# A change to a kernel

A Trainium2 kernel in raw Bass. Each change is traced through the code before it is run; then its result is given, and at the end why.

## The inputs

From the reference program:

~~~python
kernel_name = 'mk_decoder_postln_d2_seqx_r8_ce7ea5'
~~~

The reference program's inputs, by name, type and shape:

~~~text
x: float32 [4, 256, 256]
ctx_512: float32 [4, 256, 64]
L0_attn_Wqkv: float32 [768, 256]
L0_attn_bqkv: float32 [768]
L0_attn_Wout: float32 [256, 256]
L0_attn_bout: float32 [256]
L0_xattn_W_k: float32 [64, 64]
L0_xattn_b_k: float32 [64]
L0_xattn_ln_gamma: float32 [256]
L0_xattn_ln_beta: float32 [256]
L0_ffn_W_g: float32 [1024, 256]
L0_ffn_W_u: float32 [1024, 256]
L0_ffn_W_d: float32 [256, 1024]
L1_attn_wq: float32 [256, 2048]
L1_attn_bq: float32 [2048]
L1_attn_wkv: float32 [256, 1024]
L1_attn_bkv: float32 [1024]
L1_attn_wo: float32 [2048, 256]
L1_xattn_Wq: float32 [256, 256]
L1_xattn_Wkv_expand: float32 [512, 64]
L1_xattn_Wout: float32 [256, 256]
L1_ffn_gate_w: float32 [16, 256]
L1_ffn_expert_bias: float32 [16]
L1_ffn_w_gate: float32 [16, 128, 256]
L1_ffn_w_up: float32 [16, 128, 256]
L1_ffn_w_down: float32 [16, 256, 128]
L1_ffn_sw_gate: float32 [128, 256]
L1_ffn_sw_up: float32 [128, 256]
L1_ffn_sw_down: float32 [256, 128]
~~~

## The kernel

This version passes the check below. Parts that the changes do not touch are left out, as marked.

~~~python
from contextlib import ExitStack
import numpy as np
import concourse.bass as bass
from concourse import mybir
F32 = mybir.dt.float32
F32R = mybir.dt.float32r
BF16 = mybir.dt.bfloat16
U32 = mybir.dt.uint32
ACT = mybir.ActivationFunctionType
ALU = mybir.AluOpType
AX = mybir.AxisListType
P = 128
B, S, D = 4, 256, 256
TILES = B * S // P
C = D // P
NH, HD = 16, 16
G, QPG, DW = 4, 4, 128
L = 64
FF = 1024
E, I, TOPK = 16, 128, 4
# ... lines 21 to 27 left out
N_P, N_PT = 4, 3
N_E = 4
# ... lines 30 to 32 left out
KQ, KT = 3 * HD, 3 * HD + 1
class Steps:
    def __init__(self, sem):
        self.sem = sem
    def done(self, u):
        return u + (1 + AHEAD)
    def free(self, u, ring):
        return u + (1 + AHEAD - ring)
class BankUses:
# ... lines 42 to 44 left out
        self.of = {}
    def take(self, key):
        n = self.turn
        self.of[key] = (n, self.count[n])
        self.count[n] += 1
        self.turn = (n + 1) % 3
        return self.of[key]
def build(nc, t, stop=6):
    ctx = ExitStack()
    with ctx:
        def sb(name, shape, dt=F32):
            return ctx.enter_context(nc.sbuf_tensor(name, shape, dt))
        def sem(name):
            return ctx.enter_context(nc.semaphore(name))
        X = sb("X", [P, TILES, D])
        XT = sb("XT", [P, C, B * S])
        ident = sb("ident", [P, P])
# ... lines 62 to 77 left out
        qr = sb("qr", [P, 2, C, 2, S], F32R)
        kr = sb("kr", [P, 2, C, 2, S], F32R)
        stk = sb("stk", [P, 2, 2, 8, S], F32R)
        vn = sb("vn", [P, 2, 2, NH, 32])
        an = sb("an", [P, 2, C, S])
        pbuf = sb("pbuf", [P, 2 * N_E, 512])
# ... lines 84 to 90 stand in the diff
        nmax = sb("nmax", [P, N_P, 4])
        rsum = sb("rsum", [P, N_P, 4])
        rinv = sb("rinv", [P, N_P, 4])
# ... lines 94 to 159 left out
        stk_flat = stk[:, :, :, :, :].rearrange("p r a h s -> p (r a h s)")
# ... lines 161 to 163 left out
        wq_parts = qr[:, :, :, :, :].rearrange("p b c a s -> p (b c a s)").rearrange("p (a c n) -> p a c n", a=2, c=C)
        wk_parts = kr[:, 0, :, :, 0:P].rearrange("p c a n -> p a c n")
# ... lines 166 to 172 left out
        pT = pTT[:, 0, :]
        pO = [bank("pO0"), pTT[:, 1, :]]
        pG = [bank("pG0"), bank("pG1"), bank("pG2")]
# ... lines 176 to 182 stand in the diff
        qk_low = sem("qk_low")
        k_out = [sem(f"keys{w}_in_dram") for w in range(2)]
        q_out = [sem(f"queries{w}_in_dram") for w in range(2)]
        stacked = [[sem(f"stack{r}{half}_landed") for half in range(2)] for r in range(2)]
        m_land = [[sem(f"max{r}{half}_landed") for half in range(2)] for r in range(2)]
        passed = {e: sem("passed_" + e) for e in ("dve", "pe", "pool", "sp")}
# ... lines 189 to 199 left out
        n_turn = Steps(sem("n_turned_score_done"))
# ... lines 201 to 218 left out
        w_used = sem("group_projected")
# ... lines 220 to 250 left out
        def g_take(pe, k, n):
            pe.wait_ge(gread[n], k)
            return pG[n]
        def g_wait(eng, k, n):
            eng.wait_ge(gfull[n], k + 1)
            return pG[n]
        def g_result(eng, k, n):
            eng.wait_ge(gread[n], k + 1)
        def full(eng, *key):
            n, k = uses.of[key]
            return g_wait(eng, k, n), n
        def result(eng, *key):
            n, k = uses.of[key]
            g_result(eng, k, n)
# ... lines 265 to 267 left out
        BATCHES_AT = {0: 0, 4: B}
        def slot(b):
            return (b + 1) % 2
        def stack(which, e, rows, b, pr, cols):
            return stk[64 * e:64 * e + rows, slot(b), 0 if which == "q" else 1, pr, cols]
        S_KINDS = [(half, kind) for half in range(2) for kind in ("first", 0, 1)]
        T_KINDS = [(half, kind) for half in range(2) for kind in (0, 1, "quad")]
        def heads_of(kind):
            return range(4) if kind in ("first", "quad") else range(2 * kind, 2 * kind + 2)
        def pair_at(sub, b, j):
# ... lines 278 to 283 stand in the diff
            return ap.rearrange("p (h k) -> p h k", h=4 if kind == "first" else 2)
        FIRST_STEP = -13
        WIDE_AT = 67 + SH
# ... lines 287 to 334 left out
        def wide_full(eng, phase, g, what, m):
            n, k = wide_use(phase, g, what, m)
            return g_wait(eng, k, n), n
# ... lines 338 to 347 left out
        def _(pe):
            for st in (score, transp, pved, e_gu, n_score, n_turn, n_pv):
                pe.sem_inc(st.sem, AHEAD)
            for st in gfull:
                pe.sem_inc(st, START)
            def take(*key):
                n, k = uses.take(key)
                return g_take(pe, k, n), n
            def wide_score(u0, u, b, h0, kind):
# ... lines 357 to 366 left out
                    a = pe.matmul(v[:, h, :], qw[:, h0 + h, b * S + q0:b * S + q0 + P], kw[:, b * S:b * S + nk],
                                  start=False, stop=True, skip_group_check=True)
# ... lines 369 to 376 stand in the diff
                    if kind == "first":
                        pe.matmul(v[e], identb[:, :], tri[:, :, :], start=True, stop=False, skip_group_check=True)
# ... lines 379 to 381 left out
                for i, c in enumerate(heads_of(kind)):
                    for e in range(2):
                        a = pe.matmul(v[e][:, i, :], stack("q", e, KQ, b, 4 * half + c, slice(q0, q0 + P)),
                                      stack("k", e, KQ, b, 4 * half + c, slice(0, nk)),
                                      start=False, stop=True, skip_group_check=True)
                a.then_inc(n_score.sem, 1)
            def turned_scores(sub, b, j):
                half, kind = T_KINDS[j]
                if j % 3 == 0:
                    pe.wait_ge(m_land[slot(b)][half], 32 * (slot_uses(sub, b) + 1))
                pe.wait_ge(n_exp.sem, n_exp.free(pair_at(sub, b, j), 1))
# ... lines 393 to 399 left out
                for i, c in enumerate(heads_of(kind)):
                    for e in range(2):
                        a = pe.matmul(v[e][:, i, :], stack("k", e, KT, b, 4 * half + c, slice(k0, k0 + P)),
# ... lines 403 to 408 stand in the diff
                pe.wait_ge(n_out.sem, n_out.free(half_at(sub, b, half), 1))
                first = pair_at(sub, b, 3 * half)
                pe.wait_ge(n_exp.sem, n_exp.done(first + 2))
                for e in range(2):
                    for kt in range(2):
                        for c in range(4):
                            src = (pexp[:, (first + c // 2) % N_E, e, (c % 2) * S:(c % 2 + 1) * S] if kt == 0
                                   else pexp[:, (first + 2) % N_E, e, c * P:(c + 1) * P])
                            a = pe.matmul(pO[0][32 * c:32 * c + 32, e * S + kt * P:(e + 1) * S],
                                          vn[:, b % 2, kt, 8 * half + 2 * c + e, :], src,
                                          start=e == 0 and kt == 0, stop=kt == 1, skip_group_check=True)
                a.then_inc(n_pv.sem, 1)
            def turn_max(sub, b, half):
                pe.wait_ge(n_max.sem, n_max.done(pair_at(sub, b, 3 * half + 2)))
                bank, n = take("mT", sub, b, half)
                pe.transpose(bank[0:NH, 0:P], nmx[:, half, :, :, :].rearrange("p e c t -> p (e c t)"),
                             ident[:, :]).then_inc(gfull[n], 1)
            def turn_out(sub, b, half):
# ... lines 427 to 430 left out
                a.then_inc(gfull[n], 1)
# ... lines 432 to 437 left out
            def wide_value(u0, o, o0, u, first, b, h0, kind):
# ... lines 439 to 442 left out
                for q in range(4):
                    h, kt = (h0 + q, 0) if kind == "first" else (h0 + q // 2, q % 2)
                    src = probT[:, u % N_PT, q * P:(q + 1) * P]
# ... lines 446 to 451 left out
            def transpose_batch(src, *key):
# ... lines 453 to 456 left out
                a.then_inc(gfull[n], 1)
            def project(sub, b, what):
# ... lines 459 to 476 left out
                a.then_inc(gfull[n], 1)
# ... lines 478 to 500 left out
            def gated_softmax(b, o):
                bs = slice(b * S, (b + 1) * S)
                if o == 18:
# ... lines 504 to 511 left out
                    a.then_inc(gfull[n], 1)
# ... lines 513 to 515 left out
                if o == 22:
# ... lines 517 to 521 left out
                    a.then_inc(gfull[n], 1)
                if o == 24:
# ... lines 524 to 528 left out
                    a.then_inc(gfull[n], 1)
            def feed_forward(b, o):
# ... lines 531 to 533 left out
                for at, which in ((36, "gate"), (37, "up")):
                    k = f_unit(o, at)
                    if k is not None:
# ... lines 537 to 545 left out
                        a.then_inc(gfull[n], 1)
                k = f_unit(o, 39)
                if k is not None:
# ... lines 549 to 552 left out
                    a.then_inc(gfull[n], 1)
                if o in (43, 47):
# ... lines 555 to 563 left out
                    a.then_inc(gfull[n], 1)
            def gate_up(v, q):
# ... lines 566 to 568 left out
                for u, bank in ((0, pS[half]), (1, (pT, pG[2])[half])):
                    for m, (pw, px) in enumerate(PASSES * C):
# ... lines 571 to 575 left out
            def background(sub, s):
                for b, o in early(s):
                    if o == -11:
# ... lines 579 to 581 left out
                            pe.wait_ge(x_done[3], b + 1)
                        transpose_batch(X[:, 2 * b:2 * b + 2, :], "xT", sub, b)
                    if o == -10:
# ... lines 585 to 590 stand in the diff
                    for half in range(2):
                        if o == 6 * half + 7:
                            turn_max(sub, b, half)
                        if o == T_LAG + 6 * half + 9:
                            turn_out(sub, b, half)
                    if o == SH + 15:
                        for half in range(2):
                            result(pe, "oT", sub, b, half)
# ... lines 599 to 615 left out
                if sub == 0 and stop > 3 and WIDE_AT <= s < WIDE_AT + QPG + 2:
                    n = s - WIDE_AT
                    if n == 0:
                        for b in range(2):
                            result(pe, "last", 0, b)
# ... lines 621 to 623 left out
                    bank, g = take("wide", n)
                    project_wide(bank, 0, n).then_inc(gfull[g], 1)
            def stream(sub, start):
                for s in range(start, STEPS_END[sub]):
# ... lines 628 to 634 stand in the diff
                    at = pair(sub, s - T_LAG)
                    if at is not None:
                        if sub == 4 and s == T_LAG:
                            pe.wait_ge(copied.sem, copied.done(G * UW - 1))
                            pe.wait_ge(oread.sem, oread.done(G * 8 - 1))
# ... lines 640 to 646 left out
            def wide_step(phase, g, k):
                u0, o0 = g * UW, g * 8
                if k == 0:
                    for m in range(QPG + 2):
                        if phase == "first":
                            result(pe, "wide", m)
# ... lines 653 to 678 left out
                if b is not None:
# ... lines 680 to 688 left out
                    a.then_inc(gfull[n], 1)
                for what, m in wide_projection(phase, k):
# ... lines 691 to 699 left out
                    project_wide(bank, 1 if what == "second" else 0, m).then_inc(gfull[n], 1)
# ... lines 701 to 714 left out
            pe.wait_ge(consts, 2)
# ... lines 716 to 730 left out
            if stop > 5:
# ... lines 732 to 735 left out
                for n in (0, 1):
# ... lines 737 to 742 left out
                    a.then_inc(gfull[n % 2], 1)
                def down(v, q):
                    pe.wait_ge(e_lo.sem, e_lo.done(v))
                    for n in range(2):
# ... lines 747 to 752 left out
                        a.then_inc(gfull[n], 1)
# ... lines 754 to 767 left out
        def _(sp):
            def load(dst, src, key):
                sp.dma_start(dst, src).then_inc(ld[key], 16)
            def store_stacks(sub, b):
                n = BATCHES_AT[sub] + b
                keys, queries = (qkd[n, w].rearrange("(m p) x s -> p m x s", p=P) for w in (1, 0))
                sp.wait_ge(qk_low, 2 * n + 1)
                sp.dma_start(keys[:, :, 0], kr[:, b % 2, :, 0].bitcast(F32)).then_inc(k_out[b % 2], 16)
                sp.dma_start(keys[:, :, 1:3].rearrange("p m x s -> p m (x s)"),
                             kr[:, b % 2, :, :, :].bitcast(F32).rearrange("p m x s -> p m (x s)")).then_inc(k_out[b % 2], 16)
                sp.wait_ge(qk_low, 2 * n + 2)
# ... lines 779 to 805 stand in the diff
                    for e in range(2):
                        sp.dma_start(stk[64 * e:64 * e + KQ, slot(b), w, prs, :].bitcast(F32),
                                     src[e, :, prs, :]).then_inc(stacked[slot(b)][half], 16)
# ... lines 809 to 822 stand in the diff
                load(ww[:, 1024:1536].rearrange("p (c n) -> p c n", c=C)[:, :, 0:P],
                     t["wwide"][g, :, 1024:1536].rearrange("o p (c n) -> p (o c) n", c=C)[:, :, 0:P], "wqk")
            def load_group_v(g):
# ... lines 826 to 832 left out
            load(X[:, 0:2, :], x[:, 0:2, :], "xb0")
            w = t["wqkvT"].rearrange("(c p) n -> p c n", p=P)
            load(wqkv[:, :, D:2 * D], w[:, :, D:2 * D], "k")
            load(bqk[:, :], t["bqk"], "bqk")
            load(wqkv[:, :, 0:D], w[:, :, 0:D], "q")
# ... lines 838 to 845 stand in the diff
            load(cx[:, :], t["ctxT"], "ctx")
            load(bout[:, :], t["bout"].partition_broadcast(P), "a0")
            load(wout[:, :, :], t["woutT"].rearrange("(c p) n -> p c n", p=P), "a0")
# ... lines 849 to 856 left out
            for part in range(2):
                load(wd_raw[part], t["wdT"].rearrange("(c p) n -> p c n", p=P)[:, 4 * part:4 * part + 4, :], "f")
# ... lines 859 to 869 left out
            if stop > 3:
                with sp.Fori(1, G) as g:
                    sp.wait_ge(w_lo, g * 5)
                    sp.sem_inc(passed["sp"], 1)
                    load_group_qk(bass.ds(g, 1))
                    sp.wait_ge(wo_lo, g * 4)
                    sp.sem_inc(passed["sp"], 1)
                    load_group_out(bass.ds(g, 1))
                    sp.wait_ge(w_used, g)
                    sp.wait_ge(w_bias, g * 2 + START)
                    sp.sem_inc(passed["sp"], 1)
# ... lines 881 to 886 left out
            if stop > 5:
                with sp.Fori(1, E // 2) as i:
                    for s in range(2):
                        sp.wait_ge(gu_parts, i * 4 + (2 * s - 2))
                        sp.wait_ge(down_parts, i * 4 + (2 * s - 2))
                        sp.sem_inc(passed["sp"], 1)
                        load(we[:, s, :], t["wexp"][bass.ds(i * 2 + s, 1), :, :].rearrange("o p n -> p (o n)"), f"exp{s}")
                sp.wait_ge(gu_parts, 2 * E - 2)
                sp.wait_ge(down_parts, 2 * E - 2)
                load(we[:, 0, :], t["wexp"][E, :, :], "exp0")
            out = t["out"].rearrange("(t p) d -> p t d", p=P)
            for tiles, batches in ((slice(0, 4), 2), (slice(4, 6), 3), (slice(6, 8), 4)):
                sp.wait_ge(x_done[stop - 1], batches)
                sp.dma_start(out[:, tiles, :], X[:, tiles, :]).then_inc(stored, 16)
            sp.wait_ge(stored, 48)
        @block.gpsimd
        def _(pool):
            pool.sem_inc(normed.sem, AHEAD)
            pool.memset(ident[:, :], 0.0).then_inc(consts, 1)
            pool.wait_ge(consts, 1)
            pool.affine_select(out=ident[:, :], in_=ident[:, :], compare_op=ALU.not_equal, fill=1.0,
                               base=0, pattern=[[-1, P]], channel_multiplier=1).then_inc(consts, 1)
            pool.memset(tri[:, :, :], 0.0).then_inc(consts, 1)
            pool.memset(triT[:, :, :], 0.0).then_inc(consts, 1)
            pool.wait_ge(consts, 4)
            pool.affine_select(out=tri[:, :, :], in_=tri[:, :, :], compare_op=ALU.is_ge, fill=NEG,
                               base=0, pattern=[[0, 4], [-1, P]], channel_multiplier=1).then_inc(consts, 1)
            pool.affine_select(out=triT[:, :, :], in_=triT[:, :, :], compare_op=ALU.is_ge, fill=NEG,
# ... lines 915 to 922 stand in the diff
            def norm(u0, u, kind):
                pool.wait_ge(recip.sem, recip.done(u0 + u))
# ... lines 925 to 947 left out
            def low_part(low, x, high, which, sub, b):
                result(pool, which, sub, b)
                pool.tensor_tensor(low, x[:, :, :], high, ALU.subtract).then_inc(qk_low, 1)
            def background(sub, s):
# ... lines 952 to 958 left out
                for b, o in tasks(sub, s):
                    if sub == 0 and o == 12:
# ... lines 961 to 964 left out
                        pool.tensor_tensor(xb, xb, bout[:, :].unsqueeze(1).broadcast_to([P, 2, D]),
                                           ALU.add).then_inc(x_biased, 1)
# ... lines 967 to 1020 left out
            if stop > 5:
# ... lines 1022 to 1025 left out
                def split_down(e, s):
                    pool.wait_ge(gfull[1], down_k(e * 2 - 3) + 1)
# ... lines 1028 to 1038 left out
        def _(act):
# ... lines 1040 to 1047 left out
            def exp_unit(u0, u, kind):
                act.wait_ge(maxed.sem, maxed.done(u0 + u))
                act.wait_ge(transp.sem, transp.free(u0 + u, N_P))
                src, dst = by_head(pS[u % 2], kind), by_head(prob[:, u % N_P, :], kind)
# ... lines 1052 to 1055 left out
            def exp_turned(sub, b, j):
                n = pair_at(sub, b, j)
                act.wait_ge(n_turn.sem, n_turn.done(n))
# ... lines 1059 to 1061 left out
            def load_max(sub, b, half):
                result(act, "mT", sub, b, half)
                for e in range(2):
                    dst = stk[64 * e + KQ:64 * e + KT, slot(b), 0, 4 * half:4 * half + 4, :].bitcast(F32)
                    act.dma_start(dst.rearrange("p a (t q) -> p (a t) q", t=2),
                                 mT[8 * e:8 * e + 8, half, :].bitcast(F32)).then_inc(m_land[slot(b)][half], 16)
            def copy_out(sub, b, half):
                act.wait_ge(n_pv.sem, n_pv.done(half_at(sub, b, half)))
                if half == 1:
                    full(act, "oT", sub, b, 0)
                elif sub == 4 or b > 0:
                    full(act, "oT", *((sub, b - 1) if b > 0 else (0, B - 1)), 1)
                act.activation(ou[:, :], pO[0][:, :], ACT.Copy).then_inc(n_out.sem, 1)
            def copy_aT(sub, b):
                if b >= 2:
                    full(act, "out", sub, b - 2)
                elif sub == 4:
                    full(act, "out", 0, b + 2)
                bank, n = full(act, "aT", sub, b)
                act.activation(an[:, b % 2, :, :], bank[:, :].rearrange("p (c s) -> p c s", c=C),
                               ACT.Copy).then_inc(gread[n], 1)
            def queries_or_keys(sub, b, which):
# ... lines 1084 to 1091 stand in the diff
                scale = HD ** -0.5 if which == "q" else 1.0
                for dst in (qf, qr[:, b % 2, :, 0]) if which == "q" else (kf, kr[:, b % 2, :, 0]):
                    if sub == 0:
                        for m in range(2):
                            bias = bqs[:, m:m + 1] if which == "q" else bqk[:, 2 + m:3 + m]
                            a = act.activation(dst[:, m, :], bank[:, m * S:(m + 1) * S], ACT.Identity, bias=bias, scale=scale)
# ... lines 1098 to 1103 stand in the diff
                               ACT.Copy).then_inc(gread[n], 1)
            def gated_softmax(b, o):
                if o == 19:
                    if b == 0:
                        act.wait_ge(ld["a0"], 64)
                    if b > 0:
                        full(act, "sim", b - 1)
                    bank, n = full(act, "kvT", b)
                    act.activation(kvT[:, :], bank[0:L, 0:S], ACT.Identity, bias=bk[:, 0:1]).then_inc(gread[n], 1)
                if o == 23:
                    bank, n = full(act, "ctx", b)
                    act.activation(oT[:, :], bank[0:L, 0:S], ACT.Copy, scale=D ** -0.5).then_inc(gread[n], 1)
                if o == 25:
                    if b > 0:
                        act.wait_ge(x1_step, 8 * b)
                    bank, n = full(act, "sim", b)
                    act.activation(z[:, :, :], bank[:, :].rearrange("p (t d) -> p t d", t=2), ACT.Copy).then_inc(gread[n], 1)
# ... lines 1121 to 1126 left out
            def feed_forward(b, o):
                k = f_unit(o, 37)
                if k is not None:
# ... lines 1130 to 1133 left out
                    act.activation(sg[:, k % 2, :], bank[:, :], ACT.Silu,
                                   scale=finv[:, k // 2:k // 2 + 1]).then_inc(gread[n], 1)
# ... lines 1136 to 1141 left out
            def sign_weights(s):
# ... lines 1143 to 1146 left out
                else:
                    part = slice(4 * (s - 4), 4 * (s - 3))
                    act.activation(wd[:, part, :], wd_raw[s - 4], ACT.Sign).then_inc(signs, 1)
# ... lines 1150 to 1153 left out
            def hidden_high(v, q):
                act.wait_ge(e_h.sem, e_h.done(v))
                act.wait_ge(gfull[1], down_k(v - 4) + 1)
                act.activation(hid[:, q % 4, 0, :], pr[:, q % 2, :], ACT.Copy).then_inc(e_hi.sem, 1)
            def background(sub, s):
                for b, o in early(s):
                    if o == -9:
# ... lines 1161 to 1166 stand in the diff
                            load_max(sub, b, half)
                        if o == T_LAG + 6 * half + 8:
                            copy_out(sub, b, half)
# ... lines 1170 to 1175 left out
                    if o == LAST_AT[sub] + 1 and stop > (3 if sub == 0 else 5):
                        copy_xT(b, "last", sub, b)
                    if o == LAST_AT[sub] + 2 and stop > (3 if sub == 0 else 5):
                        if sub == 0 and b == 0:
                            act.wait_ge(n_turn.sem, n_turn.done(B * PAIRS - 1))
                        result(act, "last", sub, b)
                        bs = slice(b * S, (b + 1) * S)
# ... lines 1183 to 1188 left out
                if sub == 0 and stop > 2 and 30 <= s < 36:
                    sign_weights(s - 30)
                if sub == 0 and stop > 3 and 53 <= s < 58:
                    if s == 53:
                        act.wait_ge(ld["wqk"], 32)
                        for w in range(2):
                            act.wait_ge(q_out[w], 32 * (B // 2))
                            act.wait_ge(k_out[w], 32 * (B // 2))
                    high_piece(W_PIECES[s - 53], w_hi)
                if sub == 0 and stop > 3 and s == 60:
                    act.wait_ge(ld["w"], 16)
                    bias_tables(0)
            def stream(sub, start):
                for s in range(start, STEPS_END[sub]):
                    at = pair(sub, s - T_LAG)
                    if at is not None:
                        if sub == 4 and s == T_LAG:
                            act.wait_ge(transp.sem, transp.done(G * UW - 1))
                            act.wait_ge(pved.sem, pved.done(G * UW - 1))
# ... lines 1208 to 1211 left out
            def bias_tables(g):
                act.wait_ge(ld["wv"], g * 48 + 48)
                if not (isinstance(g, int) and g == 0):
                    act.wait_ge(w_used, g)
                act.activation(bws[:, :], bw[:, :], ACT.Copy, scale=DW ** -0.5).then_inc(w_bias, 1)
                act.wait_ge(w_bias, g * 2 + (START + 1))
                for h in range(QPG + 1):
                    bias = bws[:, h:h + 1] if h < QPG else bw[:, h:h + 1]
# ... lines 1220 to 1224 left out
            def wide_step(phase, g, k):
                u0 = g * UW
                if 1 <= k < 5:
                    if k == 1:
# ... lines 1229 to 1231 left out
                        if phase == "first":
                            act.wait_ge(n_turn.sem, n_turn.done(B * PAIRS - 1))
                    high_piece(WO_PIECES[k - 1], wo_hi)
                p = k - SECOND_AT[phase] - 6
                if 0 <= p < 5 and phase != "last":
                    if p == 0:
                        act.wait_ge(ld["wqk"], g * 32 + 64)
                        act.wait_ge(w_used, g + 1)
# ... lines 1240 to 1272 left out
            if stop > 4:
                stream(4, WIDE_STEPS["last"] - FRONT_STEPS)
            if stop > 5:
                for n in (0, 1):
                    bank = g_wait(act, base[5][n], n)
                    act.activation(sc_[:, 4 * n:4 * (n + 1), :], bank[:, 0:4 * E].rearrange("p (t e) -> p t e", e=E),
                                   ACT.Sigmoid).then_inc(gread[n % 2], 1)
# ... lines 1280 to 1286 left out
        def _(dve):
            for st in (maxed, recip, copied, e_h, e_lo, n_max):
                dve.sem_inc(st.sem, AHEAD)
            for st in gread:
                dve.sem_inc(st, START)
# ... lines 1292 to 1297 stand in the diff
                    full(dve, "mT", *((sub, b - 1) if b > 0 else (0, B - 1)), half)
                dve.wait_ge(n_score.sem, n_score.done(pair_at(sub, b, j)))
                dst = nmx[:, half, :, :, 0] if kind == "first" else nmx[:, half, :, 2 * kind:2 * kind + 2, 1]
                dve.reduce_max(dst, pSS[:, :, :].rearrange("p e (h k) -> p e h k", h=4 if kind == "first" else 2), AX.X,
                               negate=True).then_inc(n_max.sem, 1)
            def copy_max(sub, b, half):
                if BATCHES_AT[sub] + b > 0:
                    before = (sub, b - 1) if b > 0 else (0, B - 1)
                    dve.wait_ge(m_land[slot(before[1])][half], 32 * (slot_uses(*before) + 1))
                bank, n = full(dve, "mT", sub, b, half)
                dve.tensor_copy(mT[:, half, :], bank[0:NH, 0:P]).then_inc(gread[n], 1)
            def divide_out(sub, b, half):
                at = 2 * half_at(sub, b, half)
                bank, n = full(dve, "oT", sub, b, half)
                v = bank[:, :].rearrange("p (g d) -> p g d", d=32)
                if at > 0:
                    before = half_at(sub, b, half) - 1
                    result(dve, "oT", sub if before >= 2 * BATCHES_AT[sub] else 0, before // 2 % B, before % 2)
# ... lines 1316 to 1327 left out
                a.then_inc(gread[n], 1)
            def max_unit(u0, u, kind):
                dve.wait_ge(score.sem, score.done(u0 + u))
                v = by_head(pS[u % 2], kind)
                dve.reduce_max(nmax[:, u % N_P, 0:v.shape[1]], v, AX.X, negate=True).then_inc(maxed.sem, 1)
# ... lines 1333 to 1341 left out
            def ln_stats(sub, b):
# ... lines 1343 to 1355 left out
                dve.tensor_scalar(veps[:, b, :], mv[:, b, :, 1], EPS_LN, None, ALU.add).then_inc(ln_step[sub], 1)
# ... lines 1357 to 1362 left out
            def add_out(sub, b):
# ... lines 1364 to 1370 left out
                dve.tensor_tensor(xb, bank[:, :].rearrange("p (t d) -> p t d", t=2), xb, ALU.add).then_inc(gread[n], 1)
# ... lines 1372 to 1377 left out
            def values(sub, b):
# ... lines 1379 to 1386 left out
                src = bank[:, :].rearrange("p (t h d) -> p t h d", t=2, d=HD)
# ... lines 1388 to 1442 left out
            def feed_forward(b, o):
                at = 10 * b
                if o == 31:
# ... lines 1446 to 1456 left out
                    dve.tensor_scalar(fve[:, :], fmv[:, :, 1], EPS_F, None, ALU.add).then_inc(f_step, 1)
                if o == 32:
# ... lines 1459 to 1464 left out
                    dve.reduce_max(amax[:, :], xn[:, :, :], AX.X, apply_absolute_value=True).then_inc(f_step, 1)
# ... lines 1466 to 1472 left out
                if o == 33:
# ... lines 1474 to 1478 left out
                    dve.tensor_scalar(xn[:, :, :], xn[:, :, :], -128.0, ROUND, ALU.max, ALU.add).then_inc(f_step, 1)
                if o == 35:
                    bank, n = full(dve, "qT", b)
                    dve.tensor_scalar(qT[:, :, :], bank[:, :].rearrange("p (c s) -> p c s", c=C), ROUND, None,
                                      ALU.subtract).then_inc(gread[n], 1)
                k = f_unit(o, 38)
                if k is not None:
# ... lines 1486 to 1490 left out
                    dve.scalar_tensor_tensor(pr[:, k % 2, :], bank[:, :], finv[:, k // 2:k // 2 + 1],
                                             sg[:, k % 2, :], ALU.mult, ALU.mult).then_inc(gread[n], 1)
                k = f_unit(o, 41)
                if k is not None:
                    bank, n = full(dve, "prT", b, k)
                    dve.wait_ge(f_hi, 4 * b + k + 1)
                    dve.tensor_tensor(prT[:, k % 2, 1, :], bank[:, :], prT[:, k % 2, 0, :],
                                      ALU.subtract).then_inc(gread[n], 1)
                if o in (44, 48):
                    q = (o - 44) // 4
                    bank, n = full(dve, "down", b, q)
                    dve.tensor_tensor(X[:, 2 * b + q, :], bank[:, 0:D], X[:, 2 * b + q, :], ALU.add).then_inc(gread[n], 1)
# ... lines 1503 to 1517 left out
            def background(sub, s):
                for b, o in early(s):
                    if sub == 4 and o == -13:
                        wide_read(dve, "last", G - 1, "out", b)
                        ln_stats(3, b)
                    if sub == 4 and o == -12:
# ... lines 1524 to 1529 stand in the diff
                    for half in range(2):
                        if o == 6 * half + 8:
# ... lines 1532 to 1547 left out
                if sub == 0 and stop > 3 and WIDE_AT < s <= WIDE_AT + QPG + 2:
# ... lines 1549 to 1553 left out
                    wide_result(bank, 0, n).then_inc(gread[g], 1)
# ... lines 1555 to 1562 left out
            def wide_step(phase, g, k):
                u0, o0 = g * UW, g * 8
                if k == 0 and phase == "last":
                    for n in range(2):
                        dve.wait_ge(gread[n], gk(3, g, n))
                def results(wanted):
                    for what, m in wide_projection(phase, k - 1):
# ... lines 1570 to 1579 left out
                        wide_result(bank, 1 if what == "second" else 0, m).then_inc(gread[n], 1)
                results("second")
                if k == SECOND_AT[phase] + 6:
                    for m in range(QPG + 2):
                        wide_read(dve, phase, g, "second", m)
                    dve.sem_inc(w_used, 1)
# ... lines 1586 to 1605 left out
                if b is not None:
                    bank, n = wide_full(dve, phase, g, "out", b)
                    if phase == "middle":
                        dve.wait_ge(gread[n], wide_use(phase, g, "out", b)[1])
                    xb = X[:, 2 * b:2 * b + 2, :]
                    dve.tensor_tensor(xb, bank[:, :].rearrange("p (t d) -> p t d", t=2), xb, ALU.add).then_inc(gread[n], 1)
# ... lines 1612 to 1638 left out
            if stop > 4:
                stream(4, WIDE_STEPS["last"] - FRONT_STEPS)
            if stop > 5:
# ... lines 1642 to 1645 left out
                dve.tensor_tensor(sel[:, :, :], sc_[:, :, :], eb[:, :].unsqueeze(1).broadcast_to(wide), ALU.add).then_inc(e_step, 1)
# ... lines 1647 to 1651 left out
                for q in range(TILES):
                    a = dve.max_index(topi[:, q, :], top[:, q, :], sel[:, q, :])
                a.then_inc(e_step, 1)
# ... lines 1655 to 1661 stand in the diff
                a.then_inc(e_step, 1)
                dve.wait_ge(e_step, 5)
                dve.tensor_reduce(pick[:, :, :], eq[:, :, :, :].rearrange("p t k e -> p t e k"), AX.X, ALU.add).then_inc(e_step, 1)
# ... lines 1665 to 1667 left out
                dve.tensor_reduce(csum[:, :], cws[:, :, :], AX.X, ALU.add).then_inc(e_step, 1)
# ... lines 1669 to 1674 left out
                def combine(v, q):
                    for n in range(2):
                        bank = g_wait(dve, down_k(v, n), n)
                        dve.wait_ge(gread[n], down_k(v, n))
# ... lines 1679 to 1683 left out
                        a.then_inc(gread[n], 1)
# ... lines 1685 to 1687 left out
                with dve.Fori(0, E // 2) as i:
                    dve.wait_ge(gread[1], down_k(i * 4))
# ... lines 1690 to 1698 left out
                dve.wait_ge(gread[1], down_k(2 * E))
                expert_weights(slice(E, E + 1), 0).then_inc(e_cw, 1)
# ... lines 1701 to 1766 left out
~~~

## The check

Each version is built for the chip and then run in the instruction-level simulator with its race detector on. The run must end, and the outputs must be finite and agree with the reference within bounds. A version can fail by a data race, a semaphore race, a deadlock, NaN or inf, wrong values, a read of memory that it has not written, or a refusal by the build. The simulator fills memory that was never written with NaN and refuses most reads of bytes that still belong to an earlier tile.

## Change 1, to the kernel above

~~~diff
--- before.py
+++ after.py
@@ -84,7 +84,9 @@
         prob, probT, pexp = pbuf[:, 0:N_P, :], pbuf[:, N_P:N_P + N_PT, :], pbuf[:, :, :].rearrange("p (n e) k -> p n e k", e=2)
         nmx = sb("nmx", [P, 2, 2, 4, 2])
         mT = sb("mT", [NH, 2, P], F32R)
-        ones = sb("ones", [NH, P], F32R)
+        fold = sb("fold", [P, 32])
+        rows = sb("rows", [P, 2, 2, P], F32R)
+        one_row = sb("one_row", [P, 1])
         ou = sb("ou", [P, 512])
         orv = sb("orv", [P, 16])
         aq = sb("aq", [P, 2, D])
@@ -176,7 +178,7 @@
         ld = {k: sem("loaded_" + k) for k in ("xb0", "xb1", "xb2", "xb3", "k", "q", "v", "bqk", "bv", "a0", "x1", "ctx", "f", "w", "x2", "e",
                                               "wqk", "wv", "wo", "exp0", "exp1")}
         consts = sem("consts")
-        ones_set = [sem(f"stack{r}_ones_set") for r in range(2)]
+        rows_made = sem("row_patterns")
         vn_zeroed = sem("values_zeroed")
         gfull = [sem(f"general{n}_full") for n in range(3)]
         gread = [sem(f"general{n}_read") for n in range(3)]
@@ -278,6 +280,10 @@
             return (BATCHES_AT[sub] + b) * PAIRS + j
         def slot_uses(sub, b):
             return BATCHES_AT[sub] // 2 + b // 2
+        DIRECT = (0, 1)
+        COPIES = {"q": ((0, 2), (1,)), "k": ((0, 1), (2,))}
+        def stores(sub):
+            return BATCHES_AT[sub] // B + 1
         def half_at(sub, b, half):
             return 2 * (BATCHES_AT[sub] + b) + half
         def by_head(ap, kind):
@@ -369,8 +375,12 @@
                 a.then_inc(score.sem, 1)
             def max_scores(sub, b, j):
                 half, kind = S_KINDS[j]
-                if j % 3 == 0:
-                    pe.wait_ge(stacked[slot(b)][half], 64 * (slot_uses(sub, b) + 1))
+                if j % 3 == 0 and b in DIRECT:
+                    for which in ("k", "q"):
+                        for w in range(2):
+                            result(pe, "rows", sub, b, which, half, w)
+                elif j % 3 == 0:
+                    pe.wait_ge(stacked[slot(b)][half], 64 * stores(sub))
                 pe.wait_ge(n_max.sem, n_max.free(pair_at(sub, b, j), 1))
                 v = [by_head(pS[e], kind) for e in range(2)]
                 for e in range(2):
@@ -403,6 +413,21 @@
                                       stack("q", e, KT, b, 4 * half + c, slice(q0, S)),
                                       start=False, stop=True, skip_group_check=True)
                 a.then_inc(n_turn.sem, 1)
+            def replicate(sub, b, which):
+                n = BATCHES_AT[sub] + b
+                pe.wait_ge(qk_low, 2 * n + (1 if which == "k" else 2))
+                if n == 0 and which == "k":
+                    pe.wait_ge(rows_made, 4)
+                src = kr if which == "k" else qr
+                for half in range(2):
+                    for w in range(2):
+                        bank, g = take("rows", sub, b, which, half, w)
+                        for i in range(2):
+                            p = slice(32 * (2 * w + i), 32 * (2 * w + i) + 32)
+                            for part in range(2):
+                                a = pe.matmul(bank[:, i * S:(i + 1) * S], rows[p, 1 if which == "k" else 0, part, :],
+                                              src[p, b % 2, half, part, :], start=part == 0, stop=part == 1)
+                        a.then_inc(gfull[g], 1)
             def weighted_values(sub, b, half):
                 if half == 0:
                     result(pe, "v", sub, b)
@@ -585,6 +610,9 @@
                         project(sub, b, "k")
                     if o == -9:
                         project(sub, b, "q")
+                    for at, which in ((-7, "k"), (-6, "q")):
+                        if o == at and b in DIRECT:
+                            replicate(sub, b, which)
                 for b, o in tasks(sub, s):
                     if o == 5:
                         project_values(sub, b)
@@ -628,7 +656,7 @@
                     at = pair(sub, s)
                     if at is not None:
                         if sub == 0 and s == 0:
-                            pe.wait_ge(consts, 10)
+                            pe.wait_ge(consts, 9)
                         if sub == 4 and s == 0:
                             pe.wait_ge(exped.sem, exped.done(G * UW - 1))
                         max_scores(sub, *at)
@@ -779,27 +807,12 @@
                 sp.dma_start(queries[:, :, 2], qr[:, b % 2, :, 0].bitcast(F32)).then_inc(q_out[b % 2], 16)
                 sp.dma_start(queries[:, :, 0:2].rearrange("p m x s -> p m (x s)"),
                              qr[:, b % 2, :, :, :].bitcast(F32).rearrange("p m x s -> p m (x s)")).then_inc(q_out[b % 2], 16)
-            def ones_row(b):
-                sp.wait_ge(consts, 8)
-                for e in range(2):
-                    sp.dma_start(stk[64 * e + KQ:64 * e + KT, slot(b), 1, :, :].bitcast(F32)
-                                 .rearrange("p h (t k) -> p (h t) k", t=2), ones[:, :].bitcast(F32)).then_inc(ones_set[slot(b)], 16)
             def load_stacks(sub, b, half):
                 n = BATCHES_AT[sub] + b
-                if b >= 2:
-                    sp.wait_ge(n_turn.sem, n_turn.done(pair_at(sub, b - 2, 3 * half + 2)))
-                elif half == 0:
-                    if sub == 4:
-                        if b == 0:
-                            sp.wait_ge(w_used, G)
-                        else:
-                            for batch in range(B):
-                                wide_full(sp, "last", G - 1, "out", batch)
-                        ones_row(b)
-                    sp.wait_ge(ones_set[slot(b)], BATCHES_AT[sub] // B * 32 + 32)
+                sp.wait_ge(n_turn.sem, n_turn.done(pair_at(sub, b - 2, 3 * half + 2)))
                 if half == 0:
-                    sp.wait_ge(k_out[b % 2], 32 * slot_uses(sub, b) + 32)
-                    sp.wait_ge(q_out[b % 2], 32 * slot_uses(sub, b) + 32)
+                    sp.wait_ge(k_out[b % 2], 32 * stores(sub))
+                    sp.wait_ge(q_out[b % 2], 32 * stores(sub))
                 prs = slice(4 * half, 4 * half + 4)
                 for w in (1, 0):
                     src = qkd[n, w].rearrange("(pr e d) x s -> e (d x) pr s", e=2, d=HD)
@@ -809,14 +822,11 @@
             def stream(sub, start, end):
                 for s in range(start, end):
                     for b, o in early(s):
-                        if o == -6:
+                        if o == -6 and b not in DIRECT:
                             store_stacks(sub, b)
-                        if o == -5 and b < 2:
-                            load_stacks(sub, b, 0)
-                            load_stacks(sub, b, 1)
                     for b, o in tasks(sub, s):
                         for half in range(2):
-                            if o == 6 * half - 5 and b >= 2:
+                            if o == 6 * half - 5 and b not in DIRECT:
                                 load_stacks(sub, b, half)
             def load_group_qk(g):
                 load(ww[:, 0:1024], t["wwide"][g, :, 0:1024].rearrange("o p n -> p (o n)"), "wqk")
@@ -838,8 +848,6 @@
             load(X[:, 2:4, :], x[:, 2:4, :], "xb1")
             load(wqkv[:, :, 2 * D:3 * D], w[:, :, 2 * D:3 * D], "v")
             load(bv[:, :], t["bv"].partition_broadcast(P), "bv")
-            for b in range(2):
-                ones_row(b)
             for b in range(2, B):
                 load(X[:, 2 * b:2 * b + 2, :], x[:, 2 * b:2 * b + 2, :], f"xb{b}")
             stream(0, -6, 0)
@@ -915,8 +923,6 @@
                                base=0, pattern=[[0, 4], [1, P]], channel_multiplier=-1).then_inc(consts, 1)
             pool.tensor_copy(identb[:, :], ident[:, :]).then_inc(consts, 1)
             pool.wait_ge(consts, 7)
-            pool.memset(ones[:, :].bitcast(F32), 1.0).then_inc(consts, 1)
-            pool.wait_ge(consts, 8)
             pool.memset(mhalf[:, :], -0.5).then_inc(consts, 1)
             pool.iota(iota[:, :], pattern=[[1, E]], base=0, channel_multiplier=0,
                       allow_small_or_imprecise_dtypes=True).then_inc(consts, 1)
@@ -1084,8 +1090,12 @@
                 n = BATCHES_AT[sub] + b
                 if sub == 4 and b < 2:
                     act.wait_ge(w_used, G)
-                if slot_uses(sub, b) > 0:
-                    act.wait_ge((q_out if which == "q" else k_out)[b % 2], 32 * slot_uses(sub, b))
+                if b not in DIRECT:
+                    for half in range(2):
+                        for w in range(2):
+                            full(act, "rows", sub, b - 2, which, half, w)
+                elif sub == 4:
+                    act.wait_ge((q_out if which == "q" else k_out)[b % 2], 32 * stores(0))
                 if n > 0:
                     act.wait_ge(qk_low, 2 * n - (1 if which == "k" else 0))
                 bank, g = full(act, which, sub, b)
@@ -1098,6 +1108,21 @@
                     else:
                         a = act.activation(dst[:, :, :], bank[:, :].rearrange("p (m s) -> p m s", m=2), ACT.Copy, scale=scale)
                 a.then_inc(gread[g], 1)
+            def key_rows(sub, b):
+                if sub == 4:
+                    if b == 0:
+                        act.wait_ge(w_used, G)
+                    else:
+                        for batch in range(B):
+                            wide_full(act, "last", G - 1, "out", batch)
+                elif b == 0:
+                    act.wait_ge(rows_made, 4)
+                for half in range(2):
+                    for w in range(2):
+                        bank, n = full(act, "rows", sub, b, "k", half, w)
+                        act.activation(stk[:, slot(b), 1, 4 * half + 2 * w:4 * half + 2 * w + 2, :],
+                                       bank[:, :].rearrange("p (h s) -> p h s", h=2), ACT.Identity,
+                                       bias=one_row[:, 0:1]).then_inc(gread[n], 1)
             def copy_xT(b, *key):
                 bank, n = full(act, *key)
                 act.activation(XT[:, :, b * S:(b + 1) * S], bank[:, :].rearrange("p (c s) -> p c s", c=C),
@@ -1161,6 +1186,8 @@
                         queries_or_keys(sub, b, "k")
                     if o == -8:
                         queries_or_keys(sub, b, "q")
+                    if o == -7 and b in DIRECT:
+                        key_rows(sub, b)
                 for b, o in tasks(sub, s):
                     for half in range(2):
                         if o == 6 * half + 9:
@@ -1292,6 +1319,26 @@
             dve.memset(vn[:, :, :, :, :], 0.0).then_inc(vn_zeroed, 1)
             dve.wait_ge(vn_zeroed, 1)
             dve.memset(vn[:, :, :, :, HD:HD + 1], 1.0).then_inc(vn_zeroed, 1)
+            dve.wait_ge(consts, 2)
+            dve.tensor_reduce(fold[:, :], ident[:, :].rearrange("p (j c) -> p c j", j=4), AX.X, ALU.add).then_inc(rows_made, 1)
+            dve.tensor_tensor(one_row[:, :], ident[:, KQ:KT], ident[:, 64 + KQ:64 + KT], ALU.add).then_inc(rows_made, 1)
+            dve.memset(rows[:, :, :, :].bitcast(F32), 0.0).then_inc(rows_made, 1)
+            dve.wait_ge(rows_made, 3)
+            for w, which in enumerate(("q", "k")):
+                for part in range(2):
+                    v = rows[:, w, part, :].rearrange("p (e r) -> p e r", e=2)[:, :, 0:KQ].rearrange("p e (d x) -> p e d x", x=3)
+                    for x in COPIES[which][part]:
+                        a = dve.tensor_copy(v[:, :, :, x], fold[:, :].rearrange("p (e d) -> p e d", e=2))
+            a.then_inc(rows_made, 1)
+            def query_rows(sub, b):
+                if sub == 4 and b == 1:
+                    for batch in range(B):
+                        wide_full(dve, "last", G - 1, "out", batch)
+                for half in range(2):
+                    for w in range(2):
+                        bank, n = full(dve, "rows", sub, b, "q", half, w)
+                        dve.tensor_copy(stk[:, slot(b), 0, 4 * half + 2 * w:4 * half + 2 * w + 2, :],
+                                        bank[:, :].rearrange("p (h s) -> p h s", h=2)).then_inc(gread[n], 1)
             def max_narrow(sub, b, j):
                 half, kind = S_KINDS[j]
                 if j % 3 == 0 and BATCHES_AT[sub] + b > 0:
@@ -1524,6 +1571,8 @@
                         ln_apply(3, b)
                     if o == -10:
                         copy_xT(b, "xT", sub, b)
+                    if o == -6 and b in DIRECT:
+                        query_rows(sub, b)
                 for b, o in tasks(sub, s):
                     if o == 6:
                         values(sub, b)
@@ -1655,7 +1704,7 @@
                 dve.wait_ge(e_step, 3)
                 dve.tensor_copy(topf[:, :, :], topi[:, :, :]).then_inc(e_step, 1)
                 dve.wait_ge(e_step, 4)
-                dve.wait_ge(consts, 10)
+                dve.wait_ge(consts, 9)
                 for q in range(TOPK):
                     a = dve.tensor_tensor(eq[:, :, q, :], iota[:, :].unsqueeze(1).broadcast_to(wide),
                                           topf[:, :, q:q + 1].broadcast_to(wide), ALU.is_equal)
~~~

### Trace

1. The hunks, in order.
   - `ones` goes. `fold` [P,32], `rows` [P,2,2,P] F32R and `one_row` [P,1] come in.
   - Semaphores `ones_set[r]` go, `rows_made` comes.
   - `DIRECT`, `COPIES` and `stores(sub)` are defined.
   - `max_scores`: batches 0 and 1 wait on the "rows" bank results; the others wait `stacked` >= `64 * stores(sub)`.
   - `replicate` on the PE: four "rows" takes per `which`, from `kr`/`qr` into general banks, called at o = -7 and -6.
   - `consts` thresholds go from 10 to 9 in two places, with one Pool memset and one wait removed.
   - SP: `ones_row` goes, and `store_stacks` and `load_stacks` run only for b = 2, 3, with `k_out`/`q_out` waits of `32 * stores(sub)`.
   - ACT: new waits in `queries_or_keys`, and `key_rows` writing `stk[:, slot, 1]`.
   - DVE: pattern construction, and `query_rows` writing `stk[:, slot, 0]`.

2. Space. `rows` takes 2048 bytes per partition, `fold` 128, `one_row` 4, and `ones` returned 512. Growth is under 2 KiB. The full list of buffers is left out, so no total can be formed.

3. Pattern values. `fold[p, c]` sums `ident` over j, giving 1 where p mod 32 = c. A `rows` column is 64e + 3d + x and holds `fold[p, 16e + d]`. For queries, `(0, 2)` take the high part and `(1,)` the low part. The DMA layout stores high, low, high through `queries[:, :, 0:2]` and `queries[:, :, 2]`. For keys, `((0, 1), (2,))` matches high, high, low. Both agree.

4. Are heads placed the same way? The old source was `(pr e d)` over 256 rows, so chunk `half`, partitions 32(2w+i) to +31, is pair 4·half + 2w + i. For half 1, w 1, i 1 this is pair 7, written at `stk[..., 6:8, :]` index 1. For half 0, w 0, i 0 it is pair 0. They match.

5. The ones row. `ident[:, 48] + ident[:, 112]` is 1 at partitions 48 and 112, which is 64e + KQ. The bias adds it in `key_rows`. Later `load_stacks` for b = 2 writes only KQ rows, so partition 48 keeps the one from b = 0. `query_rows` writes 0 into row 48 of the query side before `load_max` fills it. The DMA follows `mT`, which follows the maxima, which follow the scores that waited on `result(pe, "rows", ...)`. The chain orders the two writes.

6. Counts of `consts`. Increments used to be 7, then ones 8, mhalf 9, iota 10. Now mhalf is 8 and iota 9, and both changed waits ask for 9. The DVE's new `wait_ge(consts, 2)` covers the `ident` memset and its affine_select. `rows_made` gets three increments, a wait for 3, then the fourth on the last copy. PE and ACT wait for 4.

7. PSUM writes by `replicate`. Within one `take`, i = 0 and i = 1 use partitions 32(2w) and 32(2w+1) as the contraction rows: for w = 0, row tiles 0 and 32. Both write all 128 partitions of one bank, at columns 0:256 and 256:512, with no wait between. Is that safe? The Trainium skill's PSUM page says that two TensorE writes from different row tiles of one tiling mode into one bank × quadrant raise a collision, and the tiling text leaves that ordering to software. The older `max_scores` gives each e its own bank. This is a real hazard on silicon. Whether the simulator's race detector models two writes on one PE queue as a conflict cannot be told from the printed lines. It stays open as a possible earlier failure. The second `start=True` clears bits only after the i = 0 group is finished, so values survive it.

8. Bank rotation. At o = -7 the PE takes four "rows" banks of three, so the fourth waits for ACT's first read. ACT reaches `key_rows` in the same step, after the queries at -8. At o = -6 the DVE reads the query ones. No cycle appears among the printed lines.

9. Reuse of `kr`/`qr`. Batch 2 writes half 0 of the buffers after `full(act, "rows", 0, 0, which, half, w)`, which covers all of `replicate`'s reads of batch 0. Batch 0 of sub 4 must follow the DMA store of batch 2 in sub 0, and waits `32 * stores(0)` = 32. This matches one store of two DMAs, 16 each.

10. SP counts. In sub 0 only b = 2 and b = 3 call `store_stacks`. `b % 2` sends b = 2 to index 0 and b = 3 to index 1. After sub 0, `k_out[0]`, `k_out[1]`, `q_out[0]` and `q_out[1]` each stand at 32. `load_stacks` waits 32 in sub 0 and 64 in sub 4, which fits. `stacked` gets 4 DMAs × 16 = 64 per half, against waits of 64 and 128, which also fits.

11. Who else waits on these semaphores? Removed stores demand a look at every reader. ACT's `background` still has, untouched by any hunk:
   `if s == 53:` ... `act.wait_ge(q_out[w], 32 * (B // 2))` and `act.wait_ge(k_out[w], 32 * (B // 2))`, under `sub == 0 and stop > 3`.
   B // 2 = 2, so the threshold is 64 for each w. Before the change, batches 0 and 2 gave `q_out[0]` 2 × 32 = 64, and batches 1 and 3 gave `q_out[1]` 64. Now each holds 32.

12. Can later work supply the missing 32? The only printed increments of `q_out` and `k_out` are in `store_stacks`. The next calls are sub 4, b = 2 and b = 3. Those wait `qk_low` >= 2·6 + 1 = 13, which needs ACT's projections of sub 4. On the ACT queue these come after s = 53 of sub 0. They also need `w_used` = G, and the wide work needs the `high_piece(W_PIECES[...], w_hi)` calls behind this same wait. ACT therefore waits for a store that needs ACT, on every schedule. `stop` defaults to 6, so the branch is taken.

13. Does step 53 run in sub 0? `WIDE_AT` = 67 + SH and the adjacent `s == 60` branch place it in the same stream. The passing kernel needs these weight pieces for the wide phase, so the branch is reached.

14. Weighing. The unsatisfiable wait of steps 11 and 12 is certain. The row-tile sharing of a bank in step 7 occurs earlier in the run, but whether the check reports it is uncertain. The forecast is a hang: ACT stops at `q_out[0]` >= 64 with the semaphore at 32, and the other engines run dry behind it.

Verdict before the run: it deadlocks (chance of passing: 3 in 100).

### Result

The version failed with a data race.

~~~text
PsumBankConflict: PSUM bank conflict (core 0): PE WRITE(pG1) and the earlier PE WRITE(pG1) both use PSUM bank 6, partitions 0-31, and nothing orders them: the earlier instruction is PE instruction #25 and engine PE is only synchronized with PE instructions through #15. PSUM collision: two Tensor Engine matmuls from different row tiles (stationary operands at SBUF partitions 0 and 32, tiling mode 32x128) write the same PSUM bank quadrant (partitions 0-127 and 0-127) without ordering. The PE array runs different row tiles of one tiling mode concurrently; on trn2 this is NRT error 1004 (PSUM_COLLISION) at 4 or more fp32 columns per matmul and silently wrong sums at 1-2 columns.
Prior Instruction I-99 :  PE Matmult out=[dt.float32@pG1_set:[[512, 128], [1, 256]]] in=[dt.float32r@kr_set+256:[[2048, 32], [1, 256]], dt.float32r@rows_set+384:[[512, 32], [1, 128]]] start_tensor_calc=False stop_tensor_calc=True tile_size=(32, 128) tile_position=(0, 0) 
Current Instruction I-100 :  PE Matmult out=[dt.float32@pG1_set+256:[[512, 128], [1, 256]]] in=[dt.float32r@kr_set+65536:[[2048, 32], [1, 256]], dt.float32r@rows_set+16640:[[512, 32], [1, 128]]] start_tensor_calc=True stop_tensor_calc=False tile_size=(32, 128) tile_position=(32, 0) 
Prior Instruction Traceback:
  File
~~~

## Trying a fix

Step 7 found it: PE I-99 (row tile 0) and I-100 (row tile 32) write `pG1` unordered, from i = 0 and i = 1. Each bank needs one row tile, holding pairs r and r + 4. Step 11's unreachable 64 waits behind it; only 32 arrive.

~~~diff
--- before.py
+++ after.py
@@ -378,6 +378,6 @@
                 if j % 3 == 0 and b in DIRECT:
                     for which in ("k", "q"):
-                        for w in range(2):
-                            result(pe, "rows", sub, b, which, half, w)
+                        for r in range(4):
+                            result(pe, "rows", sub, b, which, r)
                 elif j % 3 == 0:
                     pe.wait_ge(stacked[slot(b)][half], 64 * stores(sub))
@@ -420,13 +420,12 @@
                     pe.wait_ge(rows_made, 4)
                 src = kr if which == "k" else qr
-                for half in range(2):
-                    for w in range(2):
-                        bank, g = take("rows", sub, b, which, half, w)
-                        for i in range(2):
-                            p = slice(32 * (2 * w + i), 32 * (2 * w + i) + 32)
-                            for part in range(2):
-                                a = pe.matmul(bank[:, i * S:(i + 1) * S], rows[p, 1 if which == "k" else 0, part, :],
-                                              src[p, b % 2, half, part, :], start=part == 0, stop=part == 1)
-                        a.then_inc(gfull[g], 1)
+                for r in range(4):
+                    bank, g = take("rows", sub, b, which, r)
+                    p = slice(32 * r, 32 * r + 32)
+                    for half in range(2):
+                        for part in range(2):
+                            a = pe.matmul(bank[:, half * S:(half + 1) * S], rows[p, 1 if which == "k" else 0, part, :],
+                                          src[p, b % 2, half, part, :], start=part == 0, stop=part == 1)
+                    a.then_inc(gfull[g], 1)
             def weighted_values(sub, b, half):
                 if half == 0:
@@ -1092,7 +1091,6 @@
                     act.wait_ge(w_used, G)
                 if b not in DIRECT:
-                    for half in range(2):
-                        for w in range(2):
-                            full(act, "rows", sub, b - 2, which, half, w)
+                    for r in range(4):
+                        full(act, "rows", sub, b - 2, which, r)
                 elif sub == 4:
                     act.wait_ge((q_out if which == "q" else k_out)[b % 2], 32 * stores(0))
@@ -1118,10 +1116,9 @@
                 elif b == 0:
                     act.wait_ge(rows_made, 4)
-                for half in range(2):
-                    for w in range(2):
-                        bank, n = full(act, "rows", sub, b, "k", half, w)
-                        act.activation(stk[:, slot(b), 1, 4 * half + 2 * w:4 * half + 2 * w + 2, :],
-                                       bank[:, :].rearrange("p (h s) -> p h s", h=2), ACT.Identity,
-                                       bias=one_row[:, 0:1]).then_inc(gread[n], 1)
+                for r in range(4):
+                    bank, n = full(act, "rows", sub, b, "k", r)
+                    act.activation(stk[:, slot(b), 1, :, :].rearrange("p (h r) s -> p h r s", h=2)[:, :, r, :],
+                                   bank[:, :].rearrange("p (h s) -> p h s", h=2), ACT.Identity,
+                                   bias=one_row[:, 0:1]).then_inc(gread[n], 1)
             def copy_xT(b, *key):
                 bank, n = full(act, *key)
@@ -1220,6 +1217,6 @@
                         act.wait_ge(ld["wqk"], 32)
                         for w in range(2):
-                            act.wait_ge(q_out[w], 32 * (B // 2))
-                            act.wait_ge(k_out[w], 32 * (B // 2))
+                            act.wait_ge(q_out[w], 32 * stores(0))
+                            act.wait_ge(k_out[w], 32 * stores(0))
                     high_piece(W_PIECES[s - 53], w_hi)
                 if sub == 0 and stop > 3 and s == 60:
@@ -1335,9 +1332,8 @@
                     for batch in range(B):
                         wide_full(dve, "last", G - 1, "out", batch)
-                for half in range(2):
-                    for w in range(2):
-                        bank, n = full(dve, "rows", sub, b, "q", half, w)
-                        dve.tensor_copy(stk[:, slot(b), 0, 4 * half + 2 * w:4 * half + 2 * w + 2, :],
-                                        bank[:, :].rearrange("p (h s) -> p h s", h=2)).then_inc(gread[n], 1)
+                for r in range(4):
+                    bank, n = full(dve, "rows", sub, b, "q", r)
+                    dve.tensor_copy(stk[:, slot(b), 0, :, :].rearrange("p (h r) s -> p h r s", h=2)[:, :, r, :],
+                                    bank[:, :].rearrange("p (h s) -> p h s", h=2)).then_inc(gread[n], 1)
             def max_narrow(sub, b, j):
                 half, kind = S_KINDS[j]
~~~

Each general bank now receives one row tile, and its reuse waits for the reader. The take count stays four per operand, and the scores wait for all four because every bank feeds both halves. The wait at step 53 matches one two-DMA store per index. The remaining risk lies in left-out waits and in the `stk` space that the wide phase shares before sub 4, which the first message could have hidden. Chance of passing: 72 in 100.

The patched version deadlocked.

~~~text
DeadlockException: Deadlock detected!
simulate(): machine quiescent with 47 timeline(s) still parked — deadlock:
  core 0 I-2829: parked on DeviceAcquire { device: Engine { engine: PE, component: WAIT_STAGE }, role: OTHER, parts: DeviceParts { mask: 65535, mode: 0 } }
  core 0 I-2829: parked on SemWait { wait: SyncWait { sync_type: semaphore, id: 127, ant_name: Some("general0_read"), wait_mode: sem_ge_imm, wait_value: Some(78), wait_reg: None }, receive_overhead_ns: 29 }
  core 0 I-2830: parked on DeviceAcquire { device: Engine { engine: PE, component: WAIT_STAGE }, role: OTHER, parts: DeviceParts { mask: 65535, mode: 0 } }
  core 0 I-2831: parked on DeviceAcquire { device: Engine { engine: PE, component: WAIT_STAGE }, role: OTHER, parts: DeviceParts { mask: 65535, mode: 0 } }
[cut]
~~~

### A second try, on top of the first

The collision is gone; a deadlock it hid shows. PE I-2829 waits for `general0_read` to reach 78; the list is cut, so the exact take is not shown. The likely fault is in the change's calls: `replicate` takes four of three banks in one step, then four more. With batches 12 steps apart, likely from the `6 * half` offsets, step 5 takes four key banks and then batch 0's "v". In step 6 the third query take needs v's bank, but DVE runs `query_rows` for all four before `values` at o == 6. Each waits for the other. Banks of the last wide phase can be caught likewise. A repair can leave takes fewer than the rotation between such reads. One row tile per step does that on all three engines.

~~~diff
--- before.py
+++ after.py
@@ -285,4 +285,13 @@
         def stores(sub):
             return BATCHES_AT[sub] // B + 1
+        rows_at = {}
+        def row_turns(sub, s, which):
+            for b, o in early(s):
+                if o == -7:
+                    rows_at[sub, b] = s
+            for b in DIRECT:
+                r = s - rows_at.get((sub, b), s + 1) - (0 if which == "k" else 3)
+                if 0 <= r < 4:
+                    yield b, r
         def half_at(sub, b, half):
             return 2 * (BATCHES_AT[sub] + b) + half
@@ -414,18 +423,18 @@
                                       start=False, stop=True, skip_group_check=True)
                 a.then_inc(n_turn.sem, 1)
-            def replicate(sub, b, which):
+            def replicate(sub, b, which, r):
                 n = BATCHES_AT[sub] + b
-                pe.wait_ge(qk_low, 2 * n + (1 if which == "k" else 2))
-                if n == 0 and which == "k":
-                    pe.wait_ge(rows_made, 4)
+                if r == 0:
+                    pe.wait_ge(qk_low, 2 * n + (1 if which == "k" else 2))
+                    if n == 0 and which == "k":
+                        pe.wait_ge(rows_made, 4)
                 src = kr if which == "k" else qr
-                for r in range(4):
-                    bank, g = take("rows", sub, b, which, r)
-                    p = slice(32 * r, 32 * r + 32)
-                    for half in range(2):
-                        for part in range(2):
-                            a = pe.matmul(bank[:, half * S:(half + 1) * S], rows[p, 1 if which == "k" else 0, part, :],
-                                          src[p, b % 2, half, part, :], start=part == 0, stop=part == 1)
-                    a.then_inc(gfull[g], 1)
+                bank, g = take("rows", sub, b, which, r)
+                p = slice(32 * r, 32 * r + 32)
+                for half in range(2):
+                    for part in range(2):
+                        a = pe.matmul(bank[:, half * S:(half + 1) * S], rows[p, 1 if which == "k" else 0, part, :],
+                                      src[p, b % 2, half, part, :], start=part == 0, stop=part == 1)
+                a.then_inc(gfull[g], 1)
             def weighted_values(sub, b, half):
                 if half == 0:
@@ -610,7 +619,7 @@
                     if o == -9:
                         project(sub, b, "q")
-                    for at, which in ((-7, "k"), (-6, "q")):
-                        if o == at and b in DIRECT:
-                            replicate(sub, b, which)
+                for which in ("k", "q"):
+                    for b, r in row_turns(sub, s, which):
+                        replicate(sub, b, which, r)
                 for b, o in tasks(sub, s):
                     if o == 5:
@@ -1107,6 +1116,6 @@
                         a = act.activation(dst[:, :, :], bank[:, :].rearrange("p (m s) -> p m s", m=2), ACT.Copy, scale=scale)
                 a.then_inc(gread[g], 1)
-            def key_rows(sub, b):
-                if sub == 4:
+            def key_rows(sub, b, r):
+                if sub == 4 and r == 0:
                     if b == 0:
                         act.wait_ge(w_used, G)
@@ -1114,11 +1123,10 @@
                         for batch in range(B):
                             wide_full(act, "last", G - 1, "out", batch)
-                elif b == 0:
+                elif b == 0 and r == 0:
                     act.wait_ge(rows_made, 4)
-                for r in range(4):
-                    bank, n = full(act, "rows", sub, b, "k", r)
-                    act.activation(stk[:, slot(b), 1, :, :].rearrange("p (h r) s -> p h r s", h=2)[:, :, r, :],
-                                   bank[:, :].rearrange("p (h s) -> p h s", h=2), ACT.Identity,
-                                   bias=one_row[:, 0:1]).then_inc(gread[n], 1)
+                bank, n = full(act, "rows", sub, b, "k", r)
+                act.activation(stk[:, slot(b), 1, :, :].rearrange("p (h r) s -> p h r s", h=2)[:, :, r, :],
+                               bank[:, :].rearrange("p (h s) -> p h s", h=2), ACT.Identity,
+                               bias=one_row[:, 0:1]).then_inc(gread[n], 1)
             def copy_xT(b, *key):
                 bank, n = full(act, *key)
@@ -1184,6 +1192,6 @@
                     if o == -8:
                         queries_or_keys(sub, b, "q")
-                    if o == -7 and b in DIRECT:
-                        key_rows(sub, b)
+                for b, r in row_turns(sub, s, "k"):
+                    key_rows(sub, b, r)
                 for b, o in tasks(sub, s):
                     for half in range(2):
@@ -1328,12 +1336,11 @@
                         a = dve.tensor_copy(v[:, :, :, x], fold[:, :].rearrange("p (e d) -> p e d", e=2))
             a.then_inc(rows_made, 1)
-            def query_rows(sub, b):
-                if sub == 4 and b == 1:
+            def query_rows(sub, b, r):
+                if sub == 4 and b == 1 and r == 0:
                     for batch in range(B):
                         wide_full(dve, "last", G - 1, "out", batch)
-                for r in range(4):
-                    bank, n = full(dve, "rows", sub, b, "q", r)
-                    dve.tensor_copy(stk[:, slot(b), 0, :, :].rearrange("p (h r) s -> p h r s", h=2)[:, :, r, :],
-                                    bank[:, :].rearrange("p (h s) -> p h s", h=2)).then_inc(gread[n], 1)
+                bank, n = full(dve, "rows", sub, b, "q", r)
+                dve.tensor_copy(stk[:, slot(b), 0, :, :].rearrange("p (h r) s -> p h r s", h=2)[:, :, r, :],
+                                bank[:, :].rearrange("p (h s) -> p h s", h=2)).then_inc(gread[n], 1)
             def max_narrow(sub, b, j):
                 half, kind = S_KINDS[j]
@@ -1568,6 +1575,6 @@
                     if o == -10:
                         copy_xT(b, "xT", sub, b)
-                    if o == -6 and b in DIRECT:
-                        query_rows(sub, b)
+                for b, r in row_turns(sub, s, "q"):
+                    query_rows(sub, b, r)
                 for b, o in tasks(sub, s):
                     if o == 6:
~~~

Key rows now run at o = -7 to -4 and query rows at -4 to -1, so a step takes at most two row banks of one batch and the last is read before the scores at o = 0. The "v" and "mT" banks then have at most two takes between them and the row read that stands in front of theirs. The cause rests on left-out loops, so another cycle in the wide phase, or a wrong static bank count there, may remain. Chance of passing: 50 in 100.

The patched version passed the check.

The patched version passed; it was not run on a chip. The patch cures the collision. The run confirms the spread of one row tile of each operand per step as a whole, not the second try's cycle around "v", a guess at left-out loops: PE had reached I-2829, which fits a wait well after step 6 of sub 0. The `s == 53` hunk was not tested alone. Given up: a burst of four row banks in one step, and half 0's scores now wait for all four.

## Why change 1 failed

The rule is in the message and in the Trainium skill's PSUM page: row tiles of one tiling mode run concurrently, and two of them may not write one bank × quadrant unordered. Disjoint columns do not help. Before the change the stacks came by DMA, and `max_scores`, which also contracts over partial rows, gives each e its own bank.

The first try's run showed a second fault, a deadlock. With three general banks, a take waits for the reader of the take three before it. That reader's queue must not wait, ahead of that read, for this take or a later one. Four row takes in one step go once round the three banks, so a read that stands behind the row reads on its engine's queue can close such a cycle. Spreading the takes ended the deadlock. Which take stopped is not shown.

A chip would be harmed by the collision: at 256 columns per matmul the page and the message give error 1004.

The trace in hindsight. Step 7 reached the exact lines and cited the rule, then left it open: "Whether the simulator's race detector models two writes on one PE queue as a conflict cannot be told". The stated check lists a race detector and the page states a collision, so this should have ranked as a fault. It also comes first: `replicate` runs at `o == -7`, long before `s == 53`.

Step 7's remark that the second `start=True` acts only after the i = 0 group has finished, "so values survive it", assumed an order between row tiles that the message denies.

Step 8 counted four takes over three banks and closed with "No cycle appears among the printed lines". It did not compare the order of takes on PE with the order of reads on ACT and DVE. With the collision mended and the takes still in one step, the run deadlocked on `general0_read`.

Steps 11 and 12 named a further fault: `32 * (B // 2)` = 64 against 32 delivered. It is likely a real hang by the printed counts (no run had it alone), and the patched version waits for `32 * stores(0)` = 32. The error in step 14 was ranking it above a collision met earlier.

To carry over. When a change adds matmuls that contract over fewer than 128 partitions, list the row tile, tiling mode and PSUM bank of each: two row tiles of one tiling mode writing one bank × quadrant need an ordering wait, an explicit drain or separate banks, even on one PE queue with disjoint columns. Then, for each new take of a rotating bank, check that the read it waits for does not stand behind a wait for that take or a later one, directly or through another engine.
